# Masked cross-attention over 6250 keys, output projection, layer norms, feed-forward block

A Trainium2 kernel in raw Bass, and a series of changes to it. Each change is traced through the code, then its result is given.

The kernel walks 7 chunks of 896 keys and, in each, 4 pairs of heads; every engine follows the same schedule of steps, and the middle chunks run in a `Fori` loop. The tensor engine writes negated scores into a ring of three PSUM slots, the vector engine adds the mask and keeps a running minimum while draining them into `prob`, and the scalar engine takes the exponential in place. The vector engine then transposes 32-by-32 blocks into `st`, the sync queue's copies move them across partitions into `pt`, and the tensor engine multiplies them with the values, while the pool engine rescales the running sums and `acc`. At the end of the last chunk and after it come the output projection, a layer norm, 16 hidden tiles of the feed-forward block and a second layer norm. Counting semaphores such as `filled`, `drained`, `xposed` and `landed` order all of this, on one engine as well as between engines.

## The inputs

The reference program's inputs, by name, type and shape:

~~~text
r_M: float32 [512, 512]
r_mask: bool [1, 512, 6250]
L0_rec_x: float32 [6250, 256]
L0_rec_Wq: float32 [512, 512]
L0_rec_Wkv: float32 [1024, 256]
L0_rec_bkv: float32 [1024]
L0_rec_Wo: float32 [512, 512]
L0_rec_bo: float32 [512]
L0_rec_W1: float32 [2048, 512]
L0_rec_b1: float32 [2048]
L0_rec_W2: float32 [512, 2048]
L0_rec_b2: float32 [512]
~~~

## The kernel

This version passes the check below. Parts that the changes do not touch are left out, as marked.

~~~python
from contextlib import ExitStack
import concourse.bass as bass
from concourse import mybir
from concourse.alu_op_type import AluOpType as ALU
ACT = mybir.ActivationFunctionType
F32 = mybir.dt.float32
F32R = mybir.dt.float32r
BF16 = mybir.dt.bfloat16
U8 = mybir.dt.uint8
P = 128
E = 512
N = 6250
D = 256
DM = 512
INNER = 512
HEADS = 8
DH = 64
FF = 2048
QT = E // P
PAIRS = HEADS // 2
U = 2 * QT
KT = 7
CHUNK = KT * P
CHUNKS = -(-N // CHUNK)
NPAD = CHUNKS * CHUNK
HALF = CHUNK // 2
TV = 2 * KT
FT = FF // P
DC = D // P
MC = DM // P
BIG = 2.0 ** 100
EPS = 1e-5
SCALE = DH ** -0.5
TERMS = ((0, 0), (0, 1), (1, 0))
RING = 3
QUAD = 4
LANES = P // QUAD
PAIR_LANDED = 16 * QUAD * QUAD
# ... lines 39 to 44 left out
    def weighted(p, kts):
        return [] if first and p < 0 else [("W", p, kt) for kt in kts]
# ... lines 47 to 129 left out
def build(nc, x, mask, mt, mn, wq, wk, wv, bk, bv, wo, bo, w1, b1, w2, b2, out):
    with ExitStack() as ctx:
        def sb(name, shape, dt, where=ctx):
            return where.enter_context(nc.sbuf_tensor(name, shape, dt))
        def psum(name, shape):
            return ctx.enter_context(nc.psum_tensor(name, shape, F32))
        def sem(name):
            return ctx.enter_context(nc.semaphore(name))
# ... lines 138 to 231 left out
        down_done, z_ready = sem("down_done"), sem("z_ready")
        def in_register(eng, value):
            return value if isinstance(value, int) else eng.to_reg(value)
        def rows(half):
            return slice(DH * half, DH * half + DH)
        def x_taken(c):
            return c + 2
        def q_bank(p):
            return slot[:, 1, p] if p < 2 else tail[:, p - 2]
        def pair_no(c, p):
            return c * PAIRS + p
        def is_past(n, bound):
            return not isinstance(n, int) or n >= bound
        def unit_use(c, p, t, h):
            at = 2 * t + h + (1 if t == QT - 1 else 0)
            return at % RING, 3 * pair_no(c, p) + at // RING + (1 if at % RING == 0 else 0)
        def keys_use(n):
            return 0 if isinstance(n, int) and n == 0 else 3 * n
        def move_buf(p, g):
            return 2 * (p % 2) + g
        def moves(c, p):
            return 2 * c + p // 2 + 1
        def chunks(eng, body):
            body(0, chunk_schedule(True, False))
            mid = chunk_schedule(False, False)
            with eng.Fori(1, CHUNKS - 1) as c:
                body(c, mid)
            body(CHUNKS - 1, chunk_schedule(False, True))
        def hidden_tiles(eng, body):
            for j in range(2):
                body(0, j)
            with eng.Fori(2, FT - 3, 2) as i:
                for j in range(2):
                    body(i, j)
            for j in range(2):
                body(FT - 2, j)
        def per_head(stat, p):
            v = stat[:, p, :].rearrange("p (h t) -> p t h", h=2)
            return v.unsqueeze(3).to_broadcast([P, QT, 2, DH])
        def head(p, h):
            start = P * (p % PAIRS) + DH * h
            return slice(start, start + DH)
        def m_bank(t):
            bank = (slot[:, 2, 1], tail[:, 0], tail[:, 1])[t % 3]
            return bank.rearrange("p (k n) -> p k n", k=MC)
        def gather_bank(p):
            return slot[:, 2, p % 2]
        def by_head(t):
            return t.rearrange("p t (h d) -> p t h d", h=2)
        def key_half(p, b, part):
            return kst[part][:, p % 2, b * HALF:b * HALF + HALF]
        block = ctx.enter_context(nc.Block())
        @block.sync
        def _(sp):
            sp.dma_start(wk_raw[:], wk).then_inc(wk_in, 16)
            for b in range(2):
                cols = slice(b * HALF, b * HALF + HALF)
                sp.dma_start(x_raw[:, :, cols], x[0, :, :, cols]).then_inc(x0_in[b], 16)
            for i in range(2):
                part = slice(i * MC // 2, (i + 1) * MC // 2)
                sp.dma_start(mt_raw[:, part], mt[:, part]).then_inc(mt_in[i], 16)
                sp.dma_start(wq_raw[:, part], wq[:, part]).then_inc(wq_in[i], 16)
            sp.dma_start(bk_sb[:], bk).then_inc(bk_in, 16)
            sp.dma_start(mask_raw[:], mask[0]).then_inc(mask_in, 16)
            sp.dma_start(wv_raw[:], wv).then_inc(wv_in, 16)
            sp.dma_start(bv_sb[:], bv).then_inc(bias_in, 16)
            sp.dma_start(b1_sb[:], b1).then_inc(bias_in, 16)
            sp.dma_start(bo_sb[:], bo.to_broadcast([P, DM])).then_inc(bias_in, 16)
            sp.dma_start(b2_sb[:], b2.to_broadcast([P, DM])).then_inc(bias_in, 16)
            def body(c, sched):
                for kind, p, i in sched:
                    if kind == "M":
                        n, buf = pair_no(c, p), move_buf(p, i)
                        read = in_register(sp, KT * (n - 1)) if is_past(n, 2) else None
                        written = in_register(sp, QT * n + 2 * i + 2)
                        sp.wait_ge(wv_lo, 1)
                        if read is not None:
                            sp.wait_ge(pv_done, read)
                        sp.wait_ge(xposed, written)
                        for turn in range(QUAD):
                            for a in (0, 2, 1, 3):
                                b = (a + turn) % QUAD
                                sp.dma_start(pt[LANES * b:LANES * b + LANES, buf, a],
                                             st[LANES * a:LANES * a + LANES, i, b]).then_inc(landed[buf], 16)
                    if kind == "Jx":
                        taken = in_register(sp, x_taken(c))
                        sp.wait_ge(zeroed, 2)
                        sp.wait_ge(xhi_ready, taken)
                        sp.wait_ge(xlo_ready, taken)
                        src = x[c + 1] if isinstance(c, int) else x[bass.ds(c + 1, 1)].rearrange("a p k n -> (a p) k n")
                        sp.dma_start(x_raw[:], src).then_inc(x_in, 16)
                    if kind == "Jm":
                        lowered = in_register(sp, (c + 1) * QT)
                        sp.wait_ge(zeroed, 2)
                        sp.wait_ge(lower_ready, lowered)
                        src = mask[c + 1] if isinstance(c, int) else mask[bass.ds(c + 1, 1)].rearrange("a p k n -> (a p) k n")
                        sp.dma_start(mask_raw[:], src).then_inc(mask_in, 16)
                    if kind == "I":
                        sp.wait_ge(filled[0], keys_use(pair_no(c, PAIRS - 1)) + 1)
                        sp.wait_ge(v_filled, KT * CHUNKS)
                        sp.wait_ge(lower_ready, CHUNKS * QT)
                        sp.dma_start(wo_raw[:], wo).then_inc(wo_in, 16)
                        sp.dma_start(m_res[:], mn).then_inc(mres_in, 16)
                        for j in range(2):
                            sp.dma_start(w1_raw[:, j], w1[j]).then_inc(w1_in[j], 16)
                            sp.dma_start(w2_raw[:, j], w2[j]).then_inc(w2_in[j], 16)
            chunks(sp, body)
            with sp.Fori(2, FT - 1, 2) as i:
                for j in range(2):
                    for taken in (w1hi, w1lo, w2hi, w2lo):
                        sp.wait_ge(taken, i - 1 + j)
                    sp.dma_start(w1_raw[:, j], w1[bass.ds(i + j, 1)].rearrange("a p k n -> (a p) k n")).then_inc(w1_in[j], 16)
                    sp.dma_start(w2_raw[:, j], w2[bass.ds(i + j, 1)].rearrange("a p n -> (a p) n")).then_inc(w2_in[j], 16)
# ... lines 345 to 349 left out
        def _(pool):
            nc.gpsimd.memset(ident[:], 0.0).then_inc(zeroed, 1)
            nc.gpsimd.memset(total[:], 0.0)
            nc.gpsimd.memset(minus_half[:], -0.5)
            nc.gpsimd.memset(acc[:], 0.0)
            nc.gpsimd.memset(negmax_old[:], 3e38).then_inc(zeroed, 1)
            pool.wait_ge(zeroed, 2)
            nc.gpsimd.affine_select(out=ident[:], in_=ident[:], compare_op=ALU.not_equal, fill=1.0, base=0,
                                    pattern=[[-1, P]], channel_multiplier=1).then_inc(ident_ready, 1)
            def lower_tile(t):
                nc.gpsimd.tensor_scalar(lower[:, t], mask_raw[:, t], -1.0, -BIG, ALU.add, ALU.mult).then_inc(lower_ready, 1)
            pool.wait_ge(mask_in, 16)
            for t in range(2):
                lower_tile(t)
            pool.wait_ge(wv_hi, 1)
            nc.gpsimd.tensor_tensor(wv2[1][:], wv_raw[:], wv2[0][:], ALU.subtract).then_inc(wv_lo, 1)
            for t in range(2, QT):
                lower_tile(t)
            def body(c, sched):
                final = isinstance(c, int) and c == CHUNKS - 1
                if final:
                    pool.wait_ge(lower_ready, CHUNKS * QT)
                    nc.gpsimd.memset(lower[:, :, N - c * CHUNK:], 2 * BIG).then_inc(lower_ready, 1)
                for kind, p, i in sched:
                    if kind == "Z":
                        n, own = pair_no(c, p), p % PAIRS
                        pool.wait_ge(exp_done, U * (n + 1))
                        nc.gpsimd.tensor_tensor(drop[:, own], negmax[:, own], negmax_old[:, own], ALU.subtract).then_inc(drop_ready, 1)
                        read = in_register(pool, n + 1)
                        pool.wait_ge(zeroed, 2)
                        pool.wait_ge(drop_ready, read)
                        nc.gpsimd.tensor_copy(negmax_old[:, own], negmax[:, own]).then_inc(stats_kept, 1)
                        pool.wait_ge(alpha_ready, n + 1)
                        nc.gpsimd.tensor_tensor(total[:, own], total[:, own], alpha[:, own], ALU.mult).then_inc(total_scaled, 1)
                        pool.wait_ge(total_scaled, n + 1)
                        nc.gpsimd.tensor_tensor(total[:, own], total[:, own], psumrow[:, own], ALU.add).then_inc(stats_kept, 1)
                        if is_past(n, PAIRS):
                            pool.wait_ge(acc_added, n - PAIRS + 1)
                        nc.gpsimd.tensor_tensor(by_head(acc[:, own]), by_head(acc[:, own]), per_head(alpha, own), ALU.mult).then_inc(acc_scaled, 1)
                    if kind == "J":
                        read, loaded, taken = [in_register(pool, v) for v in (keys_use(pair_no(c, PAIRS - 1)) + 1, 16 * (c + 1), x_taken(c + 1))]
                        made = in_register(pool, KT * (c + 1))
                        pool.wait_ge(zeroed, 2)
                        pool.wait_ge(v_filled, made)
                        pool.wait_ge(filled[0], read)
                        pool.wait_ge(x_in, loaded)
                        nc.gpsimd.tensor_copy(x2[0][:], x_raw[:]).then_inc(xhi_ready, 1)
                        pool.wait_ge(xhi_ready, taken)
                        nc.gpsimd.tensor_tensor(x2[1][:], x_raw[:], x2[0][:], ALU.subtract).then_inc(xlo_ready, 1)
                    if kind == "S" and p == PAIRS - 1 and not final:
                        j, before = unit_use(c, p, i, 1)
                        read, loaded = in_register(pool, before + 1), in_register(pool, 16 * (c + 2))
                        pool.wait_ge(zeroed, 2)
                        if i == 0:
                            pool.wait_ge(mask_in, loaded)
                        pool.wait_ge(drained[j], read)
                        lower_tile(i)
                    if kind == "O":
                        pool.wait_ge(wo_in, 16)
                        nc.gpsimd.tensor_copy(wo2[0][:], wo_raw[:]).then_inc(wohi, 1)
                        pool.wait_ge(wohi, 1)
                        nc.gpsimd.tensor_tensor(wo2[1][:], wo_raw[:], wo2[0][:], ALU.subtract).then_inc(wolo, 1)
                        pool.wait_ge(mres_in, 16)
                        pool.wait_ge(bias_in, 16 * 4)
                        nc.gpsimd.tensor_tensor(m_res[:], m_res[:], bo_sb[:].unsqueeze(1).to_broadcast([P, QT, DM]), ALU.add).then_inc(mres_ready, 1)
            chunks(pool, body)
            def hidden_lo(i, j):
                pool.wait_ge(hidhi, i + j + 1)
                nc.gpsimd.tensor_tensor(hid2[1][:, j], hid[:, j], hid2[0][:, j], ALU.subtract).then_inc(hidlo, 1)
            def inv_deviation(t, before):
                pool.wait_ge(var_ready, before + t + 1)
                nc.gpsimd.tensor_scalar(var_eps[:, t:t + 1], meanvar[:, t, 1:2], EPS, None, ALU.add).then_inc(var_kept, 1)
                pool.wait_ge(var_kept, before + t + 1)
                nc.gpsimd.tensor_tensor(rstd[:, t:t + 1], var_eps[:, t:t + 1], minus_half[:], ALU.pow).then_inc(rstd_ready, 1)
                pool.wait_ge(rstd_ready, before + t + 1)
                nc.gpsimd.tensor_scalar(shift[:, t:t + 1], meanvar[:, t, 0:1], rstd[:, t:t + 1], -1.0, ALU.mult, ALU.mult).then_inc(shift_ready, 1)
            for t in range(QT):
# ... lines 427 to 434 left out
        def _(act):
            def keys_hi(p):
                nc.scalar.activation(kst[0][:, p % 2].rearrange("p (b n) -> p b n", b=2), slot[:, 0, :, :HALF],
                                     ACT.Identity, bias=bk_sb[:, p:p + 1]).then_inc(khi_done, 1)
            act.wait_ge(wk_in, 16)
            nc.scalar.copy(wk2[0][:], wk_raw[:]).then_inc(wk_hi, 1)
            for b in range(2):
                cols = slice(b * HALF, b * HALF + HALF)
                act.wait_ge(x0_in[b], 16)
                nc.scalar.copy(x2[0][:, :, cols], x_raw[:, :, cols]).then_inc(xhi_ready, 1)
            for i in range(2):
                part = slice(i * MC // 2, (i + 1) * MC // 2)
                act.wait_ge(mt_in[i], 16)
                nc.scalar.copy(mt2[0][:, part], mt_raw[:, part]).then_inc(mt_hi, 1)
                act.wait_ge(wq_in[i], 16)
                nc.scalar.copy(wq2[0][:, part], wq_raw[:, part]).then_inc(wq_hi, 1)
            act.wait_ge(bk_in, 16)
            act.wait_ge(filled[0], 1)
            keys_hi(0)
            for p in range(PAIRS):
                act.wait_ge(q_filled, p + 1)
                nc.scalar.activation(q2[0][:, p], q_bank(p), ACT.Identity, scale=-SCALE).then_inc(qhi_done, 1)
                if p == 1:
                    act.wait_ge(wv_in, 16)
                    nc.scalar.copy(wv2[0][:], wv_raw[:]).then_inc(wv_hi, 1)
            def body(c, sched):
                for kind, p, i in sched:
                    n = pair_no(c, p)
                    if kind == "E":
                        t, h = i
                        j, before = unit_use(c, p, t, h)
                        act.wait_ge(drained[j], before + 1)
                        unit, u = prob[:, t % 2, h], QT * h + t
                        nc.scalar.activation(unit, unit, ACT.Exp, bias=negmax[:, p, u:u + 1], scale=-1.0,
                                             accum_out=psumrow[:, p, u:u + 1]).then_inc(exp_done, 1)
                    if kind == "V":
                        act.wait_ge(v_filled, KT * c + i + 1)
                        if is_past(n, 1):
                            act.wait_ge(pv_done, KT * (PAIRS * c - 1) + i + 1)
                        nc.scalar.copy(val[:, i], tp).then_inc(v_copied, 1)
                    if kind == "H":
                        act.wait_ge(filled[0], keys_use(n) + 1)
                        keys_hi(p % PAIRS)
                    if kind == "C":
                        act.wait_ge(pv_done, KT * (n + 1))
                        if is_past(n, 1):
                            act.wait_ge(f_filled, n)
                        nc.scalar.copy(outT_sb[:].rearrange("p (g t a i) -> p g a t i", g=2, a=QUAD, t=2),
                                       outT.rearrange("p (g a t i) -> p g a t i", g=2, a=QUAD, t=2)).then_inc(outT_copied, 1)
                    if kind == "B":
                        act.wait_ge(aoT_filled, p + 1)
                        nc.scalar.activation(ao2[0][:, p], gather_bank(p), ACT.Identity, bias=bv_sb[:, p:p + 1]).then_inc(aohi, 1)
                    if kind == "Z":
                        act.wait_ge(drop_ready, n + 1)
                        nc.scalar.activation(alpha[:, p % PAIRS], drop[:, p % PAIRS], ACT.Exp).then_inc(alpha_ready, 1)
            chunks(act, body)
            def up_weights_hi(n, j):
                act.wait_ge(w1_in[j], (n - j) * 8 + 16)
                nc.scalar.copy(w12[0][:, j], w1_raw[:, j]).then_inc(w1hi, 1)
            def down_weights_hi(n, j):
                act.wait_ge(w2_in[j], (n - j) * 8 + 16)
                nc.scalar.copy(w22[0][:, j], w2_raw[:, j]).then_inc(w2hi, 1)
            def layer_scale(t, before, done):
                act.wait_ge(shift_ready, before + t + 1)
                nc.scalar.activation(norm[:, t], norm[:, t], ACT.Identity, scale=rstd[:, t:t + 1], bias=shift[:, t:t + 1]).then_inc(done, 1)
            up_weights_hi(0, 0)
            up_weights_hi(1, 1)
            down_weights_hi(0, 0)
            def transposed_hi(t):
                act.wait_ge(mT_filled, t + 1)
                nc.scalar.copy(mT2[0][:, :, P * t:P * t + P], m_bank(t)).then_inc(mThi, 1)
            for t in range(QT):
                layer_scale(t, 0, m_ready)
# ... lines 508 to 510 left out
            def hidden_f32(i, j):
                n = i + j
                act.wait_ge(hid_filled, n + 1)
                if not isinstance(n, int) or n >= 2:
                    act.wait_ge(hidlo, n - 1)
                nc.scalar.activation(hid[:, j], slot[:, 2, j], ACT.Relu, bias=b1_sb[:, bass.ds(n, 1)]).then_inc(hid_f32, 1)
                if not isinstance(n, int) or n + 2 < FT:
                    up_weights_hi(n + 2, j)
                if not isinstance(n, int) or n + 1 < FT:
                    if not isinstance(n, int) or n > 0:
                        act.wait_ge(down_done, n)
                    down_weights_hi(n + 1, 1 - j)
            hidden_tiles(act, hidden_f32)
            for t in range(QT):
                layer_scale(t, QT, z_ready)
        @block.vector
        def _(dve):
            def keys_lo(p):
                nc.vector.scalar_tensor_tensor(
                    out=kst[1][:, p % 2].rearrange("p (b n) -> p b n", b=2), in0=slot[:, 0, :, :HALF], scalar=bk_sb[:, p:p + 1],
                    in1=kst[0][:, p % 2].rearrange("p (b n) -> p b n", b=2), op0=ALU.add, op1=ALU.subtract).then_inc(drained[0], 1)
            dve.wait_ge(wk_hi, 1)
            nc.vector.tensor_tensor(wk2[1][:], wk_raw[:], wk2[0][:], ALU.subtract).then_inc(wk_lo, 1)
# ... lines 534 to 538 left out
                part = slice(i * MC // 2, (i + 1) * MC // 2)
                dve.wait_ge(mt_hi, i + 1)
                nc.vector.tensor_tensor(mt2[1][:, part], mt_raw[:, part], mt2[0][:, part], ALU.subtract).then_inc(mt_lo, 1)
                dve.wait_ge(wq_hi, i + 1)
                nc.vector.tensor_tensor(wq2[1][:, part], wq_raw[:, part], wq2[0][:, part], ALU.subtract).then_inc(wq_lo, 1)
            dve.wait_ge(bk_in, 16)
            dve.wait_ge(khi_done, 1)
            keys_lo(0)
            for p in range(PAIRS):
                dve.wait_ge(qhi_done, p + 1)
                nc.vector.scalar_tensor_tensor(out=q2[1][:, p], in0=q_bank(p), scalar=-SCALE, in1=q2[0][:, p],
                                               op0=ALU.mult, op1=ALU.subtract).then_inc(qlo_done, 1)
            dve.wait_ge(zeroed, 2)
            def body(c, sched):
                final = isinstance(c, int) and c == CHUNKS - 1
                for kind, p, i in sched:
                    n = pair_no(c, p)
                    if kind == "S":
                        masks = taken = None
                        if p == 0 and (i == 0 or not final):
                            masks = in_register(dve, CHUNKS * QT + 1 if final else c * QT + i + 1)
                        if i == 0 and is_past(n, PAIRS):
                            taken = in_register(dve, 2 * (n - PAIRS + 1))
                        free = in_register(dve, QT * n + i - 1) if is_past(QT * n + i, 2) else None
                        for h in range(2):
                            j, before = unit_use(c, p, i, h)
                            written, u = in_register(dve, before + 1), QT * h + i
                            dve.wait_ge(zeroed, 2)
                            if h == 0 and free is not None:
                                dve.wait_ge(xposed, free)
                            if h == 0 and masks is not None:
                                dve.wait_ge(lower_ready, masks)
                            if h == 0 and taken is not None:
                                dve.wait_ge(stats_kept, taken)
                            dve.wait_ge(filled[j], written)
                            nc.vector.tensor_tensor_reduce(
                                out=prob[:, i % 2, h].rearrange("p (b n) -> p b n", b=2),
                                in0=slot[:, j, :, :HALF], in1=lower[:, i].rearrange("p (b n) -> p b n", b=2),
                                scale=1.0, scalar=negmax_old[:, p, u:u + 1], op0=ALU.add, op1=ALU.min,
                                accum_out=negmax[:, p, u:u + 1]).then_inc(drained[j], 1)
                    if kind == "L":
                        dve.wait_ge(khi_done, n + 1)
                        keys_lo(p % PAIRS)
                    if kind == "X":
                        g, t2 = i // 2, i % 2
                        if t2 == 0 and is_past(n, 1):
                            dve.wait_ge(landed[move_buf(p - 1, g)], PAIR_LANDED * moves(c, p - 1))
                        dve.wait_ge(exp_done, U * n + 2 * i + 2)
                        nc.vector.transpose(
                            st[:, g].rearrange("p b k (t i) -> p k b t i", t=2)[:, :, :, t2],
                            prob[:, i % 2].rearrange("p h (k b i) -> p (h k) b i", b=QUAD, i=LANES)).then_inc(xposed, 1)
                    if kind == "A":
                        dve.wait_ge(acc_scaled, n + 1)
# ... lines 592 to 594 left out
                    if kind == "N":
                        dve.wait_ge(stats_kept, 2 * (n + 1))
                        nc.vector.reciprocal(inv[:, p], total[:, p]).then_inc(inv_ready, 1)
                        dve.wait_ge(acc_added, n + 1)
# ... lines 599 to 605 left out
            def layer_norm(t, src, count):
                nc.vector.tensor_tensor(norm[:, t], src, m_res[:, t], ALU.add).then_inc(ln_step, 1)
                dve.wait_ge(ln_step, count + 1)
                nc.vector.bn_stats(stats[:, t], norm[:, t]).then_inc(ln_step, 1)
                dve.wait_ge(ln_step, count + 2)
                nc.vector.bn_aggr(meanvar[:, t], stats[:, t]).then_inc(var_ready, 1)
            def up_weights_lo(n, j):
                dve.wait_ge(w1hi, n + 1)
                nc.vector.tensor_tensor(w12[1][:, j], w1_raw[:, j], w12[0][:, j], ALU.subtract).then_inc(w1lo, 1)
            def down_weights_lo(n, j):
                dve.wait_ge(w2hi, n + 1)
                nc.vector.tensor_tensor(w22[1][:, j], w2_raw[:, j], w22[0][:, j], ALU.subtract).then_inc(w2lo, 1)
# ... lines 618 to 620 left out
            def transposed_lo(t):
                dve.wait_ge(mThi, t + 1)
                nc.vector.tensor_tensor(mT2[1][:, :, P * t:P * t + P], m_bank(t), mT2[0][:, :, P * t:P * t + P],
                                        ALU.subtract).then_inc(mTlo, 1)
# ... lines 625 to 630 left out
            def hidden_hi(i, j):
                n = i + j
                dve.wait_ge(hid_f32, n + 1)
                nc.vector.tensor_copy(hid2[0][:, j], hid[:, j]).then_inc(hidhi, 1)
                if not isinstance(n, int) or n + 2 < FT:
                    up_weights_lo(n + 2, j)
                if not isinstance(n, int) or n + 1 < FT:
                    down_weights_lo(n + 1, 1 - j)
            hidden_tiles(dve, hidden_hi)
# ... lines 640 to 644 left out
        def _(pe):
            def products(dst, stationary, moving, terms):
                for n, (a, b, k) in enumerate(terms):
                    last = nc.tensor.matmul(dst, stationary(a, k), moving(b, k), start=(n == 0), stop=(n == len(terms) - 1))
                return last
            def split(width):
                return [(a, b, k) for a, b in TERMS for k in range(width)]
            def keys_half(p, b):
                return products(slot[:, 0, b, :HALF], lambda a, k: wk2[a][:, k, P * p:P * p + P],
                                lambda m, k: x2[m][:, k, b * HALF:b * HALF + HALF], split(DC))
            pe.wait_ge(wk_hi, 1)
            pe.wait_ge(wk_lo, 1)
            for b in range(2):
                pe.wait_ge(xhi_ready, b + 1)
                pe.wait_ge(xlo_ready, b + 1)
                last = keys_half(0, b)
            last.then_inc(filled[0], 1)
            for i in range(2):
                pe.wait_ge(mt_hi, i + 1)
# ... lines 664 to 669 left out
            pe.wait_ge(wv_hi, 1)
            pe.wait_ge(wv_lo, 1)
            pe.wait_ge(ident_ready, 1)
            def project(t, start, end):
                terms = [(a, b, k) for k in range(start, end) for a, b in TERMS]
                for n, (a, b, k) in enumerate(terms):
                    last = nc.tensor.matmul(slot[:, t // 2, t % 2], ao2[a][:, k, P * t:P * t + P], wo2[b][:, k],
                                            start=(start == 0 and n == 0), stop=(end == PAIRS and n == len(terms) - 1))
                return last
            def tp_free(c, kind, p, i):
                first = isinstance(c, int) and c == 0
                if kind == "V" and i in (0, 4):
                    if first and i == 0:
                        pe.wait_ge(qlo_done, PAIRS)
                    elif first:
                        pe.wait_ge(v_copied, 4)
                    else:
                        pe.wait_ge(acc_added, pair_no(c, 0) - (1 if i == 0 else 0))
                elif kind == "V":
                    pe.wait_ge(v_copied, KT * c + i)
                elif p == -1:
                    pe.wait_ge(v_copied, KT * c + 4)
                elif p == 0:
                    pe.wait_ge(v_copied, KT * c + KT)
                else:
                    pe.wait_ge(acc_added, pair_no(c, p))
            def body(c, sched):
                for kind, p, i in sched:
                    n = pair_no(c, p)
                    if kind == "S":
                        if isinstance(c, int) and c == 0 and i == 0:
                            pe.wait_ge(qlo_done, max(2, p + 1))
                        uses = [unit_use(c, p, i, h) for h in range(2)]
                        for j, before in uses:
                            if is_past(before, 1):
                                pe.wait_ge(drained[j], before)
                        for b in range(2):
                            for part, (qa, kb) in enumerate(TERMS):
                                for h in range(2):
                                    j = uses[h][0]
                                    last = nc.tensor.matmul(slot[:, j, b, :HALF], q2[qa][rows(h), p, P * i:P * i + P],
                                                            key_half(p, b, kb)[rows(h)], start=(part == 0), stop=(part == len(TERMS) - 1))
                                    if b == 1 and part == len(TERMS) - 1:
                                        last.then_inc(filled[j], 1)
                    if kind == "V":
                        tp_free(c, kind, p, i)
                        products(tp, lambda a, k: x2[a][:, k, P * i:P * i + P], lambda m, k: wv2[m][:, k],
                                 split(DC)).then_inc(v_filled, 1)
                    if kind == "K":
                        pe.wait_ge(drained[0], keys_use(n))
                        if p == PAIRS:
                            pe.wait_ge(xhi_ready, x_taken(c + 1))
                            pe.wait_ge(xlo_ready, x_taken(c + 1))
                        for b in range(2):
                            last = keys_half(p % PAIRS, b)
                        last.then_inc(filled[0], 1)
                    if kind == "W":
                        if i == 0:
                            if is_past(n, 1):
                                pe.wait_ge(outT_copied, n)
                            for g in range(2):
                                pe.wait_ge(landed[move_buf(p, g)], PAIR_LANDED * moves(c, p))
                        if p == 0:
                            pe.wait_ge(v_copied, KT * c + i + 1)
                        first_buf = move_buf(p, 0)
                        for h in range(2):
                            moving = pt[:, first_buf:first_buf + 2, :, KT * h + i, :]
                            last = nc.tensor.matmul(outT[DH * h:DH * h + DH], val[:, i, head(p, h)], moving,
                                                    start=(i == 0), stop=(i == KT - 1))
                        last.then_inc(pv_done, 1)
                    if kind == "F":
                        tp_free(c, kind, p, i)
                        pe.wait_ge(outT_copied, n + 1)
                        for t in range(QT):
                            last = nc.tensor.transpose(tp[:, P * t:P * t + P], outT_sb[:, P * t:P * t + P], ident[:])
                        last.then_inc(f_filled, 1)
                    if kind == "G":
                        pe.wait_ge(norm_ready, p + 1)
                        if p == 0:
                            for h in range(2):
                                j, before = unit_use(c, PAIRS - 1, QT - 1, h)
                                pe.wait_ge(drained[j], before + 1)
                            j, before = unit_use(c, PAIRS - 1, 1, 1)
                            pe.wait_ge(drained[j], before + 1)
                        if p >= 2:
                            pe.wait_ge(aolo, p - 1)
                        for t in range(QT):
                            last = nc.tensor.transpose(gather_bank(p)[:, P * t:P * t + P], acc[:, p, t], ident[:])
                        last.then_inc(aoT_filled, 1)
                    if kind == "Y":
                        if p == 0 and i == 0:
                            pe.wait_ge(wohi, 1)
                            pe.wait_ge(wolo, 1)
                        if i == 0:
                            pe.wait_ge(aolo, p + 2)
                        if p == 0:
                            project(i, 0, 2)
                        elif p == 1:
                            project(i, 2, 3)
                        else:
                            project(i, 3, 4).then_inc(proj_done, 1)
            chunks(pe, body)
# ... lines 772 to 778 left out
            def up(n, j):
                pe.wait_ge(w1lo, n + 1)
                if not isinstance(n, int) or n >= 2:
                    pe.wait_ge(hid_f32, n - 1)
                terms = sorted(split(MC), key=lambda term: term[1])
                for i, (a, b, k) in enumerate(terms):
                    if isinstance(n, int) and n == 0 and i in (0, 2 * MC):
                        pe.wait_ge(mTlo if b else mThi, QT)
                    last = nc.tensor.matmul(slot[:, 2, j], w12[a][:, j, k], mT2[b][:, k], start=(i == 0), stop=(i == len(terms) - 1))
                last.then_inc(hid_filled, 1)
            def down(n, j, first, last_one):
                pe.wait_ge(w2lo, n + 1)
                pe.wait_ge(hidlo, n + 1)
                for t in range(QT):
                    for i, (a, b) in enumerate(TERMS):
                        last = nc.tensor.matmul(slot[:, t // 2, t % 2], hid2[a][:, j, P * t:P * t + P], w22[b][:, j],
                                                start=first and i == 0, stop=last_one and i == len(TERMS) - 1)
                    if last_one or t == QT - 1:
                        last.then_inc(down_done, 1)
# ... lines 798 to 806 left out
def layouts(a):
# ... lines 808 to 815 left out
    def rows(w, k):
        return w.T.reshape(k, P, -1).transpose(1, 0, 2)
    return {
        "x": x.reshape(CHUNKS, CHUNK, DC, P).transpose(0, 3, 2, 1),
        "mask": mask.reshape(QT, P, CHUNKS, CHUNK).transpose(2, 1, 0, 3),
        "mt": rows(m, MC),
# ... lines 822 to 834 left out
def kernel(**inputs):
    import numpy as np
    import concourse.bacc as bacc
    from concourse.bass_utils import run_bass_kernel_spmd
    arrays = {f"in_{k}": np.ascontiguousarray(v) for k, v in layouts({k: np.asarray(v) for k, v in inputs.items()}).items()}
    nc = bacc.Bacc("TRN2", target_bir_lowering=False, num_devices=1)
    aps = {k[3:]: nc.dram_tensor(k, v.shape, mybir.dt.from_np(v.dtype), kind="ExternalInput").ap() for k, v in arrays.items()}
    out = nc.dram_tensor("out_z", (QT, P, DM), F32, kind="ExternalOutput").ap()
    build(nc, **aps, out=out)
    r = run_bass_kernel_spmd(nc, [arrays], core_ids=[0])
    return r.results[0]["out_z"].reshape(E, DM)
~~~

## The check

Each version is built for the chip and then run in the instruction-level simulator with its race detector on. The run must end, and the outputs must be finite and agree with the reference within bounds. A version can fail by a data race (a PSUM bank conflict among them), a semaphore race, a deadlock, NaN or inf, wrong values, a read of memory that it has not written, or a refusal by the build. The simulator fills memory that was never written with NaN and refuses most reads of bytes that still belong to an earlier tile.

## Change 1, to the kernel above

~~~diff
--- before.py
+++ after.py
@@ -302,12 +302,11 @@
                 for kind, p, i in sched:
                     if kind == "M":
                         n, buf = pair_no(c, p), move_buf(p, i)
-                        read = in_register(sp, KT * (n - 1)) if is_past(n, 2) else None
-                        written = in_register(sp, QT * n + 2 * i + 2)
-                        sp.wait_ge(wv_lo, 1)
-                        if read is not None:
-                            sp.wait_ge(pv_done, read)
-                        sp.wait_ge(xposed, written)
+                        if isinstance(n, int) and n == 0 and i == 0:
+                            sp.wait_ge(wv_lo, 1)
+                        if is_past(n, 2):
+                            sp.wait_ge(pv_done, KT * (n - 1))
+                        sp.wait_ge(xposed, QT * n + 2 * i + 2)
                         for turn in range(QUAD):
                             for a in (0, 2, 1, 3):
                                 b = (a + turn) % QUAD
@@ -397,11 +396,11 @@
                         pool.wait_ge(xhi_ready, taken)
                         nc.gpsimd.tensor_tensor(x2[1][:], x_raw[:], x2[0][:], ALU.subtract).then_inc(xlo_ready, 1)
                     if kind == "S" and p == PAIRS - 1 and not final:
+                        if i == 0:
+                            pool.wait_ge(mask_in, 16 * (c + 2))
                         j, before = unit_use(c, p, i, 1)
-                        read, loaded = in_register(pool, before + 1), in_register(pool, 16 * (c + 2))
+                        read = in_register(pool, before + 1)
                         pool.wait_ge(zeroed, 2)
-                        if i == 0:
-                            pool.wait_ge(mask_in, loaded)
                         pool.wait_ge(drained[j], read)
                         lower_tile(i)
                     if kind == "O":
@@ -554,23 +553,14 @@
                 for kind, p, i in sched:
                     n = pair_no(c, p)
                     if kind == "S":
-                        masks = taken = None
                         if p == 0 and (i == 0 or not final):
-                            masks = in_register(dve, CHUNKS * QT + 1 if final else c * QT + i + 1)
+                            dve.wait_ge(lower_ready, CHUNKS * QT + 1 if final else c * QT + i + 1)
                         if i == 0 and is_past(n, PAIRS):
-                            taken = in_register(dve, 2 * (n - PAIRS + 1))
-                        free = in_register(dve, QT * n + i - 1) if is_past(QT * n + i, 2) else None
+                            dve.wait_ge(stats_kept, 2 * (n - PAIRS + 1))
                         for h in range(2):
                             j, before = unit_use(c, p, i, h)
-                            written, u = in_register(dve, before + 1), QT * h + i
-                            dve.wait_ge(zeroed, 2)
-                            if h == 0 and free is not None:
-                                dve.wait_ge(xposed, free)
-                            if h == 0 and masks is not None:
-                                dve.wait_ge(lower_ready, masks)
-                            if h == 0 and taken is not None:
-                                dve.wait_ge(stats_kept, taken)
-                            dve.wait_ge(filled[j], written)
+                            u = QT * h + i
+                            dve.wait_ge(filled[j], before + 1)
                             nc.vector.tensor_tensor_reduce(
                                 out=prob[:, i % 2, h].rearrange("p (b n) -> p b n", b=2),
                                 in0=slot[:, j, :, :HALF], in1=lower[:, i].rearrange("p (b n) -> p b n", b=2),
~~~

The change writes several waits of the "M" step, `lower_tile` and the score drain directly, drops the vector engine's `zeroed` and `xposed` waits there, and keeps `wv_lo` only for the first move. Two things are to be checked: whether each `prob[:, i % 2]` tile is fully read by its transpose before `tensor_tensor_reduce` rewrites it, and whether the single `wv_lo` wait precedes every move into `pt`.

In pair 0 the transpose of `i` = 0 reads `prob[:, 0]` after `exp_done` ≥ 2 and raises `xposed` to 1. The drain of `i` = 2 writes `prob[:, i % 2]`, the same tile, and is its first reuse. In the kernel above `free` made that drain wait for `xposed` ≥ 0 + 2 - 1 = 1. What is left is `lower_ready` ≥ 3, which the pool engine's mask tiles reach before its `body`, and `filled[j]`: `unit_use` gives at = 4, so slot 1 and count 2.

The tensor engine fills that unit after `drained[1]` ≥ 1 and `drained[2]` ≥ 1. Score drains raise those counts; the transpose raises only `xposed`. Sharing the vector queue does not replace the wait: the Trainium skill's VectorE page calls the flush between two ops a start-to-start gap, not a data-visibility fence. The write of `prob` and the transpose's read are therefore unordered, which is a data race.

The `wv_lo` place holds. Every move needs `xposed` ≥ 2, and those transposes depend through `exp_done`, `drained` and `filled` on score matmuls that stand behind `pe.wait_ge(wv_lo, 1)`.

Verdict: it fails with a data race.

Result: the version failed with a data race.

~~~text
RaceCondition: Single-core race (core 0)
WRITE(prob) without proper synchronization with prior op READ(prob) which is DVE instruction #21, but this WRITE is only synchronized with DVE instructions through #18.
Prior Instruction I-1548 : DVE StreamTranspose wait:S[exp_done]>=2 out=[dt.float32@st_set:[[7168, 128], [64, 14], [896, 4], [1, 32]]] in=[dt.float32@prob_set:[[3584, 128], [1, 1792]]]  update:S[xposed]++1
[cut]
~~~

## Change 2, to the kernel above

~~~diff
--- before.py
+++ after.py
@@ -302,12 +302,11 @@
                 for kind, p, i in sched:
                     if kind == "M":
                         n, buf = pair_no(c, p), move_buf(p, i)
-                        read = in_register(sp, KT * (n - 1)) if is_past(n, 2) else None
-                        written = in_register(sp, QT * n + 2 * i + 2)
-                        sp.wait_ge(wv_lo, 1)
-                        if read is not None:
-                            sp.wait_ge(pv_done, read)
-                        sp.wait_ge(xposed, written)
+                        if isinstance(n, int) and n == 0 and i == 0:
+                            sp.wait_ge(wv_lo, 1)
+                        if is_past(n, 2):
+                            sp.wait_ge(pv_done, KT * (n - 1))
+                        sp.wait_ge(xposed, QT * n + 2 * i + 2)
                         for turn in range(QUAD):
                             for a in (0, 2, 1, 3):
                                 b = (a + turn) % QUAD
@@ -321,9 +320,7 @@
                         src = x[c + 1] if isinstance(c, int) else x[bass.ds(c + 1, 1)].rearrange("a p k n -> (a p) k n")
                         sp.dma_start(x_raw[:], src).then_inc(x_in, 16)
                     if kind == "Jm":
-                        lowered = in_register(sp, (c + 1) * QT)
-                        sp.wait_ge(zeroed, 2)
-                        sp.wait_ge(lower_ready, lowered)
+                        sp.wait_ge(lower_ready, (c + 1) * QT)
                         src = mask[c + 1] if isinstance(c, int) else mask[bass.ds(c + 1, 1)].rearrange("a p k n -> (a p) k n")
                         sp.dma_start(mask_raw[:], src).then_inc(mask_in, 16)
                     if kind == "I":
@@ -397,11 +394,11 @@
                         pool.wait_ge(xhi_ready, taken)
                         nc.gpsimd.tensor_tensor(x2[1][:], x_raw[:], x2[0][:], ALU.subtract).then_inc(xlo_ready, 1)
                     if kind == "S" and p == PAIRS - 1 and not final:
+                        if i == 0:
+                            pool.wait_ge(mask_in, 16 * (c + 2))
                         j, before = unit_use(c, p, i, 1)
-                        read, loaded = in_register(pool, before + 1), in_register(pool, 16 * (c + 2))
+                        read = in_register(pool, before + 1)
                         pool.wait_ge(zeroed, 2)
-                        if i == 0:
-                            pool.wait_ge(mask_in, loaded)
                         pool.wait_ge(drained[j], read)
                         lower_tile(i)
                     if kind == "O":
@@ -554,23 +551,14 @@
                 for kind, p, i in sched:
                     n = pair_no(c, p)
                     if kind == "S":
-                        masks = taken = None
                         if p == 0 and (i == 0 or not final):
-                            masks = in_register(dve, CHUNKS * QT + 1 if final else c * QT + i + 1)
+                            dve.wait_ge(lower_ready, CHUNKS * QT + 1 if final else c * QT + i + 1)
                         if i == 0 and is_past(n, PAIRS):
-                            taken = in_register(dve, 2 * (n - PAIRS + 1))
-                        free = in_register(dve, QT * n + i - 1) if is_past(QT * n + i, 2) else None
+                            dve.wait_ge(stats_kept, 2 * (n - PAIRS + 1))
                         for h in range(2):
                             j, before = unit_use(c, p, i, h)
-                            written, u = in_register(dve, before + 1), QT * h + i
-                            dve.wait_ge(zeroed, 2)
-                            if h == 0 and free is not None:
-                                dve.wait_ge(xposed, free)
-                            if h == 0 and masks is not None:
-                                dve.wait_ge(lower_ready, masks)
-                            if h == 0 and taken is not None:
-                                dve.wait_ge(stats_kept, taken)
-                            dve.wait_ge(filled[j], written)
+                            u = QT * h + i
+                            dve.wait_ge(filled[j], before + 1)
                             nc.vector.tensor_tensor_reduce(
                                 out=prob[:, i % 2, h].rearrange("p (b n) -> p b n", b=2),
                                 in0=slot[:, j, :, :HALF], in1=lower[:, i].rearrange("p (b n) -> p b n", b=2),
~~~

The change simplifies waits in the "M", "Jm" and `lower_tile` steps and the score drain, dropping two `zeroed` waits and the vector engine's `xposed` wait. Two things are to be checked: whether `lower_ready` alone keeps the "Jm" load off `mask_raw` until every `lower_tile` has read it, and whether `prob[:, i % 2]` is rewritten only after its transpose has finished reading, as the race detector sees it.

`lower_tile` adds 1 to `lower_ready` for each slice of `mask_raw` it reads. Chunk 0's four tiles are made before `body`; those of chunk c + 1 stand behind `mask_in` at 16 * (c + 2), a value that only the "Jm" load of chunk c can complete. Before that load, `lower_ready` cannot exceed 4(c + 1), so reaching it means that all four slices have been read. The pool engine passed `zeroed` ≥ 2 before its first tile, so that dropped wait is implied. This place holds.

The drain of `i` = 2 in pair 0 writes `prob[:, 0]`, which the transpose of `i` = 0 reads before raising `xposed` to 1. The version it starts from waited for that 1 through `free`. Now the drain waits only for `lower_ready` ≥ 3, which the pool engine's mask tiles reach before its `body`, and for `filled[1]` ≥ 2, and the matmuls behind that last count waited for `drained[1]` ≥ 1 and `drained[2]` ≥ 1, both raised by score drains. No count on this path comes from the transpose. By the Trainium skill's VectorE page the gap between two vector ops is not a data-visibility fence, so the rewrite of `prob` races with the transpose's read.

Verdict: it fails with a data race.

Result: the version failed with a data race.

~~~text
RaceCondition: Single-core race (core 0)
WRITE(prob) without proper synchronization with prior op READ(prob) which is DVE instruction #21, but this WRITE is only synchronized with DVE instructions through #18.
Prior Instruction I-1546 : DVE StreamTranspose wait:S[exp_done]>=2 out=[dt.float32@st_set:[[7168, 128], [64, 14], [896, 4], [1, 32]]] in=[dt.float32@prob_set:[[3584, 128], [1, 1792]]]  update:S[xposed]++1
[cut]
~~~

## Change 3, to the kernel above

~~~diff
--- before.py
+++ after.py
@@ -397,11 +397,11 @@
                         pool.wait_ge(xhi_ready, taken)
                         nc.gpsimd.tensor_tensor(x2[1][:], x_raw[:], x2[0][:], ALU.subtract).then_inc(xlo_ready, 1)
                     if kind == "S" and p == PAIRS - 1 and not final:
+                        if i == 0:
+                            pool.wait_ge(mask_in, 16 * (c + 2))
                         j, before = unit_use(c, p, i, 1)
-                        read, loaded = in_register(pool, before + 1), in_register(pool, 16 * (c + 2))
+                        read = in_register(pool, before + 1)
                         pool.wait_ge(zeroed, 2)
-                        if i == 0:
-                            pool.wait_ge(mask_in, loaded)
                         pool.wait_ge(drained[j], read)
                         lower_tile(i)
                     if kind == "O":
~~~

The change moves the pool engine's `mask_in` wait ahead of the register setup and the `zeroed` wait, and passes its count as an expression. Two things are to be checked: whether `mask_in` at `16 * (c + 2)` is reachable at that point and orders the load of `mask_raw` before all four `lower_tile` calls, and whether the `drained[j]` register still holds the right count when it is waited on.

`mask_in` gets 16 from the first mask load and 16 from each "Jm" step, so chunk c's load brings it to 16 * (c + 2). That load needs `lower_ready` at 4(c + 1), supplied by tiles the pool engine made earlier. Between the wait's old and new position stand only register setup and `pool.wait_ge(zeroed, 2)`, which the pool engine had already passed before `body`. No increment lies in that gap, so the pool engine withholds nothing new from any engine. The wait stands at `i == 0`, ahead of `lower_tile(0)` and of the tiles behind it. Per the Trainium skill's DMA page the full 16 means that all data has landed, and the next load waits for these tiles.

The `drained` counts come from `unit_use(c, p, i, 1)` with n = 4c + 3. For `i` = 0 to 3 they are slot 1 at 3n + 1, slot 0 at 3n + 3, slot 2 at 3n + 2 and slot 2 at 3n + 3. `read` is now computed after the `mask_in` wait, and only a constant `zeroed` wait separates it from its use. `c` does not change within a trip, so the count is the same.

Verdict: it passes the check.

Result: the version passed the check.

## Change 4, to the kernel above

~~~diff
--- before.py
+++ after.py
@@ -746,11 +746,9 @@
                     if kind == "G":
                         pe.wait_ge(norm_ready, p + 1)
                         if p == 0:
-                            for h in range(2):
-                                j, before = unit_use(c, PAIRS - 1, QT - 1, h)
-                                pe.wait_ge(drained[j], before + 1)
-                            j, before = unit_use(c, PAIRS - 1, 1, 1)
-                            pe.wait_ge(drained[j], before + 1)
+                            emptied = dict(unit_use(c, PAIRS - 1, t, h) for t in range(QT) for h in range(2))
+                            for j in range(RING):
+                                pe.wait_ge(drained[j], emptied[j] + 1)
                         if p >= 2:
                             pe.wait_ge(aolo, p - 1)
                         for t in range(QT):
~~~

The change replaces the explicit `drained` waits before the first "G" step with a loop over `RING`, taking its counts from a dictionary built over all `unit_use` results of the last pair. Two things are to be checked: whether the entry kept for each key is that slot's last use, and whether the three `drained` counts cover every read of the banks that `gather_bank` and `project` overwrite.

The generator runs t from 0 to 3 and h from 0 to 1, so `at` takes 0, 1, 2, 3, 4, 5, 7, 8. Slot 0 appears at 0 and 3, slot 1 at 1, 4 and 7, slot 2 at 2, 5 and 8. `dict` keeps the last pair for each key: `at` = 3, 7 and 8. In the last chunk the last pair is n = 6 * 4 + 3 = 27, and `before` is 81 + 1 + 1, 81 + 2 and 81 + 2, which is 83 each time. All three waits ask for 84. The removed lines asked for 84 on slots 1, 2 and 0; only the order differs, with nothing between the waits.

`gather_bank` writes `slot[:, 2, p % 2]`, and `project` writes `slot[:, t // 2, t % 2]`, so slots 0 and 1 with both banks. Over 28 pairs, `drained[1]` and `drained[2]` rise three times per pair. `drained[0]` rises twice for scores and once in `keys_lo`, which runs behind `khi_done` and so covers the scalar engine's key read too. Each total is 84, so the waits cover every drain. `project` reads `ao2`, which is made from the gathered transposes, so it follows them.

Verdict: it passes the check.

Result: the version passed the check.

## Change 5, to the kernel above

~~~diff
--- before.py
+++ after.py
@@ -479,8 +479,7 @@
                         act.wait_ge(pv_done, KT * (n + 1))
                         if is_past(n, 1):
                             act.wait_ge(f_filled, n)
-                        nc.scalar.copy(outT_sb[:].rearrange("p (g t a i) -> p g a t i", g=2, a=QUAD, t=2),
-                                       outT.rearrange("p (g a t i) -> p g a t i", g=2, a=QUAD, t=2)).then_inc(outT_copied, 1)
+                        nc.scalar.copy(outT_sb[:], outT).then_inc(outT_copied, 1)
                     if kind == "B":
                         act.wait_ge(aoT_filled, p + 1)
                         nc.scalar.activation(ao2[0][:, p], gather_bank(p), ACT.Identity, bias=bv_sb[:, p:p + 1]).then_inc(aohi, 1)
~~~

The copy from `outT` to `outT_sb` becomes a flat copy in place of one that rearranges the columns between `g a t i` and `g t a i`. Two things are to be checked: whether the column order that the "W" matmuls leave in `outT` is the one the "F" slices `outT_sb[:, P * t:P * t + P]` need, and whether the flat `outT_sb[:]` and `outT` views match in shape and extent.

The vector transpose works on 32-by-32 blocks, so query lane i of quadrant a in tile 2g + t lands in `st` on quadrant a's partitions, at position (t i) of the last dimension. The copies put it in `pt[..., buf, a]`. In "W", `moving` is `pt[:, first_buf:first_buf + 2, :, KT * h + i, :]`, so `outT` column 256g + 64a + 32t + i holds query 256g + 128t + 32a + i. The "F" step cuts `outT_sb` into 128-column slices, one per query tile, to be added to `acc`, which is laid out by tile and scaled by each query's own `alpha`.

Without the reorder, the two indices agree only where 32a = 96t, that is for (a, t) = (0, 0) and (3, 1). That is 64 of every 256 columns. The other 384 of 512 queries receive another query's weighted values; column 32, for instance, is query 128 but is filed as query 32 of tile 0.

Both views are 128 by 512: two h halves of 64 partitions, and 2 * 4 * 64 columns. The flat copy therefore builds, moves every element and keeps its waits. Only the placement is wrong, and the attention output with it.

Verdict: it gives wrong values.

Result: the version gave wrong values.

~~~text
output 0 (512, 512): relative error 9.130e-02 (under 2e-2 is asked for); farthest at (294, 331): 1.7681355476379395 for 0.8020308017730713
~~~
